# A change to a kernel

A Trainium2 kernel in raw Bass. Each change is traced through the code before it is run; then its result is given, and at the end why.

## The inputs

From the reference program:

~~~python
kernel_name = 'mk_prb_d2_jaxref_r8_84cf0d'
~~~

The reference program's inputs, by name, type and shape:

~~~text
L0_attn_x: float32 [8, 256, 128]
L0_attn_Wq: float32 [128, 128]
L0_attn_Wk: float32 [128, 128]
L0_attn_Wv: float32 [128, 128]
L0_attn_Wo: float32 [128, 128]
L0_attn_bo: float32 [128]
L0_attn_planes_T: float32 [8, 32]
L0_attn_protos_T: float32 [4, 16]
L0_attn_logit_temp: float32 []
L0_ffn_router_w: float32 [128, 8]
L0_ffn_router_b: float32 [8]
L0_ffn_w1: float32 [8, 128, 1024]
L0_ffn_b1: float32 [8, 1024]
L0_ffn_w2: float32 [8, 512, 128]
L0_ffn_b2: float32 [8, 128]
L1_attn_W_q: float32 [128, 128]
L1_attn_W_k: float32 [128, 128]
L1_attn_W_v: float32 [128, 128]
L1_attn_W_b: float32 [128, 4]
L1_attn_conv_w_q: float32 [128, 4]
L1_attn_conv_w_k: float32 [128, 4]
L1_attn_conv_w_v: float32 [128, 4]
L1_attn_fir_short_w: float32 [4, 32, 3]
L1_attn_fir_long_w: float32 [4, 32, 31]
L1_attn_W_fuse1: float32 [512, 256]
L1_attn_b_fuse1: float32 [256]
L1_attn_W_fuse2: float32 [256, 16]
L1_attn_b_fuse2: float32 [16]
L1_attn_others_log_tau: float32 [4]
L1_attn_norm_w: float32 [32]
L1_attn_W_o: float32 [128, 128]
L1_ffn_router_kernel_DE: float32 [128, 8]
L1_ffn_kernel_gating_EDF: float32 [8, 128, 256]
L1_ffn_kernel_up_EDF: float32 [8, 128, 256]
L1_ffn_kernel_down_EFD: float32 [8, 256, 128]
~~~

## The kernel

This version passes the check below. Parts that the changes do not touch are left out, as marked.

~~~python
import numpy as np
import concourse.bass as bass
from concourse import mybir
from contextlib import ExitStack
F32 = mybir.dt.float32
BF16 = mybir.dt.bfloat16
I32 = mybir.dt.int32
ALU = mybir.AluOpType
ACT = mybir.ActivationFunctionType
AX = mybir.AxisListType.X
NT = 16
NB = 8
T = 2048
EPS = 1e-5
NTL = (23, 39)
ISQ8 = 1.0 / float(np.sqrt(np.float32(8.0)))
class Waits:
    def __init__(self, e):
        self.e = e
        self.past = {}
    def wait_ge(self, event, more=None):
        sem, value = event if more is None else (event, more)
        if value > self.past.get(id(sem), 0):
            self.past[id(sem)] = value
            self.e.wait_ge(sem, value)
    def wait_all(self, events):
        for event in events:
            self.wait_ge(event)
class Count:
    def __init__(self, sem):
        self.sem = sem
        self.n = 0
    def after(self, instruction):
        instruction.then_inc(self.sem, 1)
        self.n += 1
        return (self.sem, self.n)
    @property
    def last(self):
        return (self.sem, self.n)
class Fills:
    def __init__(self, filled, drained):
        self.filled, self.drained = filled, drained
        self.count = [0] * 8
        self.holder = [None] * 8
        self.of, self.before = {}, {}
    def plan(self, step, *banks):
        k = banks[0]
        self.count[k] += 1
        self.of[step] = (k, self.count[k])
        self.before[step] = {self.holder[b]: 0 for b in banks if self.holder[b] is not None}
        for b in banks:
            self.holder[b] = step
    def bank(self, step):
        return self.of[step][0]
    def free(self, step):
        return [self.empty(s) for s in self.before[step]]
    def full(self, step):
        k, n = self.of[step]
        return (self.filled[k], n)
    def empty(self, step):
        k, n = self.of[step]
        return (self.drained[k], n)
def merged(lists):
    order = []
    for k, steps in enumerate(lists):
        for i, s in enumerate(steps):
            order.append(((i + 0.5) / len(steps), k, i, s))
    order.sort(key=lambda x: x[:3])
    return [s for _, _, _, s in order]
def weighted(steps, weight, others):
    total = sum(weight(s) for s in steps)
    res, seen, k = [], 0.0, 0
    for s in steps:
        res.append(s)
        seen += weight(s)
        while k < len(others) and (k + 1) * total <= seen * len(others) + 1e-9 * total:
            res.append(others[k])
            k += 1
    return res + others[k:]
def pipelined(steps, n):
    lags = [lag for _, lag in steps]
    return [(name, m - lag) for m in range(n + max(lags)) for name, lag in steps if 0 <= m - lag < n]
LATE = {"DVE1": {}, "ACT1": {}, "DVE2": {}, "ACT2": {}}
PLAN = {"fir": (("vh",), ("sub", 12)), "ffn": (("qq",), ("r0", 4, 1)), "gates": (16, 31, 36), "width": (11, 11, 11), "lags": (4, 2, 3, 1),
        "weights": {"gr": 0.5, "sub": 1.0, "bi": 0.5, "bo": 0.5, "r0": 0.5, "r1": 0.5, "r2": 0.5}}
def late(order, places):
    return [s for _, _, s in sorted((i + places.get(s[0], 0) + 0.5 * (s[0] in places), i, s) for i, s in enumerate(order))]
def order_one():
    attn = [("proj", 0), ("ds", 0)]
    for a in range(NB + 1):
        c = a - 1
        if a < NB:
            attn += [("lmm", a, 0), ("kv", a)]
        if a == 0:
            attn += [("experts", 0)] + [("scatter", n) for n in range(12)]
        if c >= 0:
            attn += [("bucket", c)]
        if a < NB:
            attn += [("exp", a, 0)]
        if c >= 0:
            attn += [("turn", c), ("sc", c, 0)]
        if a < NB:
            attn += [("lmm", a, 1)]
            if a % 2 == 0:
                attn += [("q", a // 2, 0), ("q", a // 2, 1)]
        if a == 0:
            attn += [("bias", 0)]
        if c >= 0:
            attn += [("sc", c, 1)]
        if a < NB:
            attn += [("exp", a, 1)]
        if c >= 0:
            attn += [("mt", c)]
        if a < NB:
            attn += [("fin", a, 0)]
        if a == 0:
            attn += [("scatter", n) for n in range(12, NT)] + [("bias", 1)]
        if c >= 0:
            attn += [("pair", c, 0)]
        if a + 1 < NB:
            attn += [("proj", a + 1)]
        if c >= 0:
            attn += [("pair", c, 1), ("av", c, 0), ("half", c, 0)]
        if a < NB:
            attn += [("fin", a, 1)]
        if a == 0:
            attn += [("bias", 2)]
        if c >= 0:
            attn += [("av", c, 1), ("half", c, 1), ("norm", c)]
    ffn = pipelined((("g0", 2), ("h0", 1), ("t0", 2), ("x0", 0), ("y0", 2)), NTL[0])
    lo, hi = attn.index(("lmm", 1, 0)) + 1, attn.index(("bucket", NB - 1))
    b = NB - 1
    last = [("bucket", b), ("turn", b), ("sc", b, 0), ("sc", b, 1), ("wc", 0), ("mt", b), ("wc", 1), ("pair", b, 0), ("wc", 2), ("ln1", 0), ("pair", b, 1), ("rt", 1, 0),
            ("ln1", 1), ("av", b, 0), ("rt", 1, 1), ("av", b, 1), ("ln1", 2), ("half", b, 0), ("half", b, 1), ("rt", 1, 2), ("norm", b),
            ("ln1", 3), ("rt", 1, 3)]
    return attn[:lo] + merged([attn[lo:hi], ffn]) + [("weights1",), ("diag",)] + [("back0", n) for n in range(NT)] + last
class Pool:
    def __init__(self, units):
        self.units = {u: -1 for u in units}
    def take(self, at, until, n):
        order = sorted(self.units, key=lambda u: (max(self.units[u], -1), u))[:n]
        assert all(self.units[u] < at for u in order), (at, self.units)
        for u in order:
            self.units[u] = until
        return order
def order_two():
    A = [("pj", 1, 0), ("ds", 1)] + [("scatter1", n) for n in range(2 * NT)] + [("pj", 1, c) for c in range(1, 4)]
# ... lines 148 to 155 left out
    fin = [[("fin", u, c) for c in range(2)] for u in range(2)]
    for m, (at, width) in enumerate(zip(PLAN["gates"], PLAN["width"])):
# ... lines 158 to 160 left out
    def spread(lo, hi, steps):
        a, b = A.index(lo) + 1, A.index(hi)
        A[a:b] = merged([A[a:b], steps])
    A[A.index(("pj", 2, 3)) + 1:A.index(("pj", 2, 3)) + 1] = [("stack", c) for c in range(2)]
    fir = []
    for c in range(4):
        fir += [("fl", c, q) for q in range(4)] + [("fs", c)] + ([("stack", c + 2)] if c < 2 else [])
    spread(*PLAN["fir"], fir)
    ffn = pipelined(tuple(zip(("y1", "g1", "t1", "h1"), PLAN["lags"])) + (("x1", 0),), NTL[1])
    lo, hi = A.index(PLAN["ffn"][0]) + 1, A.index(PLAN["ffn"][1])
    weights = PLAN["weights"]
    backs = [("back1", i) for i in range(2 * NT)]
    return A[:lo] + weighted(A[lo:hi], lambda s: weights.get(s[0], 0), ffn) + merged([A[hi:] + last, backs])
def plan_banks(psum, one, two):
# ... lines 175 to 178 left out
    at = {s: i for i, s in enumerate(one)}
    wide, single = Pool([(0, 1), (2, 3), (4, 5)]), Pool([(6,), (7,)])
    def small(step, s):
        psum.plan(step, *single.take(at[s], at[s], 1)[0])
    for s in one:
# ... lines 184 to 187 left out
        elif s[0] in ("lmm", "sc", "pair"):
# ... lines 189 to 191 left out
            small(s, s)
            psum.plan(("wo", s[1]), 13 - psum.bank(s))
            single.units[(13 - psum.bank(s),)] = at[s]
        elif s[0] in ("kv", "q", "bucket", "turn", "mt", "av", "half", "h0"):
            small(s, s)
        elif s[0] == "g0":
            a, g = wide.take(at[s], at[("y0", s[1])], 1)[0]
            psum.plan(("f0a", s[1]), a)
            psum.plan(("f0g", s[1]), g)
        elif s[0] == "t0":
            psum.plan(s, psum.bank(("f0g", s[1])))
        elif s[0] == "y0":
            psum.plan(s, psum.bank(("f0a", s[1])))
        elif s[0] in ("ln1", "ds", "wc"):
            small(s, s)
        elif s == ("rt", 1, 0):
            psum.plan(("rt", 1), *wide.take(at[s], at[("rt", 1, 3)], 1)[0])
    ring, wide, expert = 0, 0, 0
    for s in two:
# ... lines 211 to 216 left out
        elif s[0] in ("pj", "gr", "hid", "lg", "fin", "h1", "fs"):
            psum.plan(s, ring % 3)
            ring += 1
        elif s[0] in ("bi", "bo", "r1") or (s[0] == "r0" and s[1]):
# ... lines 221 to 230 left out
        elif s[0] == "g1":
            psum.plan(s, 4 + expert % 3)
            expert += 1
        elif s[0] in ("t1", "y1"):
            psum.plan(s, psum.bank(("g1", s[1])))
def build(nc, io, out):
    ctx = ExitStack()
    with ctx:
        def sem(name):
            return ctx.enter_context(nc.semaphore(name))
        def sb(name, shape, dt=F32):
            return ctx.enter_context(nc.sbuf_tensor(name, shape, dt))
        ONE, TWO = order_one(), order_two()
        ps = ctx.enter_context(nc.psum_tensor("ps", [128, 4096], F32))
        psum = Fills([sem(f"filled{i}") for i in range(8)], [sem(f"drained{i}") for i in range(8)])
        plan_banks(psum, ONE, TWO)
        def bank(step):
            return ps[:, 512 * psum.bank(step):512 * psum.bank(step) + 512]
        def unit(step):
            return ps[:, 512 * psum.bank(step):512 * psum.bank(step) + 1024]
        def s_full(step):
            return psum.filled[psum.bank(step)]
        def s_empty(step):
            return psum.drained[psum.bank(step)]
        X = sb("X", [128, NT, 128])
        XT = sb("XT", [128, NB, 259])
        ident = sb("ident", [128, 128])
# ... lines 258 to 263 left out
        ohT = sb("ohT", [128, 40], BF16)
        small = sb("small", [128, 1885])
        KV1 = sb("KV1", [128, 768])
        BIGN = 45526
        BIG = sb("BIG", [128, BIGN])
        cursor, scur = [0], [0]
        def take(n):
            a = cursor[0]
            cursor[0] += n
            assert cursor[0] <= BIGN, cursor
            return BIG[:, a:a + n]
        def tiny(n):
            a = scur[0]
            scur[0] += n
            assert scur[0] <= 1885
            return small[:, a:a + n]
# ... lines 280 to 289 left out
        wo1 = take(128)
        TH2 = [take(512) for _ in range(2)]
        SS = [take(512) for _ in range(2)]
        ST = [take(512) for _ in range(2)]
        XS = [take(128) for _ in range(4)]
        XsT = [take(128) for _ in range(2)]
        YS = [take(128) for _ in range(3)]
        ZR = take(512)
        GA = [ZR[:, 128 * k:128 * k + 128] for k in range(4)]
        shared = cursor[0]
        W1 = take(8 * 1024)
        W2r = take(8 * 4 * 128)
        wqT, wkv, wkN, woT = take(128), take(256), take(128), take(128)
        BPl, PB, PBd = take(512), take(512), take(128)
        WqP = take(256).rearrange("p (u n) -> p u n", u=2)
        bo_b, rw = take(128), take(8)
        b12w = take(1152)
        b12f = b12w[0:24, :]
        b12z = take(576)
        b12 = b12z.bitcast(BF16)
        bpart = take(192)[0:24, :].bitcast(BF16)
        QT = take(2 * T).rearrange("p (u t) -> p u t", u=2)
        KV = take(NT * 256).rearrange("p (n c) -> p n c", n=NT)
        TH = take(1024).rearrange("p (g t) -> p g t", g=4)
        P = [take(2048) for _ in range(3)]
# ... lines 315 to 317 left out
        BV = [take(16 * 9 + 24) for _ in range(2)]
        bz = [take(512).rearrange("p (u q s) -> p u q s", u=2, q=2) for _ in range(2)]
        EX = take(4096)
        ET = [EX[:, 1024 * k:1024 * k + 1024] for k in range(4)]
        AT, ATT = b12w[:, 0:256], b12w[:, 256:512]
        Wproj = take(512)
        XN0 = EX[:, 2048:4096].rearrange("p (n d) -> p n d", n=NT)
        cursor[0] = shared
        WGUf, WDNf = take(8 * 512), take(8 * 2 * 128)
        WGU = WGUf.rearrange("p (e n) -> p e n", e=8)
        WDN = WDNf.rearrange("p (e j n) -> p e j n", e=8, j=2)
        VPf = take(8 * 287)
        VP = VPf.rearrange("p (b t) -> p b t", b=8)
        DC = VPf[:, 0:1536].rearrange("p (w k n) -> p w k n", w=3, k=4)
        Vh = take(2048)
        WC = Vh[:, 0:1536].rearrange("p (w k n) -> p w k n", w=3, k=4)
        VBh = take(2048)
        XN1 = VBh.rearrange("p (n d) -> p n d", n=NT)
        KQT = take(4096)
        KNh = take(2048)
        LT = take(2048)
        TT = take(2048)
        early = cursor[0]
        STK = [take(4 * 574).rearrange("p (i x) -> p i x", i=4) for _ in range(2)]
        TMP = take(2048)
        FS, FL, DEL = take(2048), take(2048), take(2048)
        LG = take(1024).rearrange("p (i g n) -> p i g n", i=4, g=8)
        SG = take(128).rearrange("p (i n) -> p i n", i=4)
        cursor[0] = early
        HID = take(4096).rearrange("p (m t) -> p m t", m=2)
# ... lines 348 to 356 left out
        lg, oh, oh2, oh1, ex8 = (tiny(128).rearrange("p (n e) -> p n e", n=NT) for _ in range(5))
        l2 = oh
        mx8, m8b, m2 = tiny(16), tiny(16), tiny(16)
        pos, posi, exi, exf = tiny(32), tiny(32).bitcast(I32), tiny(40).bitcast(I32), tiny(40)
        MX = [tiny(64) for _ in range(2)]
# ... lines 362 to 368 left out
        S = KV1[:, 0:256].rearrange("p (b k) -> p b k", b=8)
        Rr = KV1[:, 256:512].rearrange("p (b k) -> p b k", b=8)
        Ur = KV1[:, 512:768].rearrange("p (b k) -> p b k", b=8)
        def v3(a):
            return a.rearrange("p (c k) -> p c k", k=32)
        def c4(a):
            return a.rearrange("p (b n k) -> p b n k", b=8, n=8)
        def fv(a):
            return a.rearrange("p (b t) -> p b t", b=8)
        def b4(a):
            return a.rearrange("p (b k) -> p b k", b=4)
        def bc_last(ap, n):
            return ap.rearrange("p (n o) -> p n o", o=1).to_broadcast([128, ap.shape[1], n])
        def bc_mid(ap, n):
            return ap.rearrange("p (o e) -> p o e", o=1).to_broadcast([128, n, ap.shape[1]])
        def last4(ap, n):
            return ap.rearrange("p b (n o) -> p b n o", o=1).to_broadcast([128, 8, 2, n])
        def tokens(n):
            o = 3 + 128 * (n % 2)
            return XT[:, n // 2, o:o + 128]
        def part(a, m):
            return fv(a)[:, :, 64 * m:64 * m + 64]
        def part4(a, m):
            return c4(a)[:, :, 2 * m:2 * m + 2, :]
# ... lines 393 to 399 left out
        def gate_views(m):
            lv = LGv[:, :, 2 * m:2 * m + 2, :]
            return lv, lv[:, :, :, 0:3], [lv[:, :, :, 8 + k] for k in range(4)]
        def blocks(i, w):
            v = DEL[:, 32 * i:32 * i + 1]
            return bass.AP(v.tensor, v.offset, [list(v.ap[0]), [528, 2], [1024, 2], [1, w]])
        d_x = [sem(f"d_x{c}") for c in range(4)]
        d_c, d_wa, d_w0, d_w1, d_w3, d_w2 = (sem("d_" + n) for n in ("c", "wa", "w0", "w1", "w3", "w2"))
        C_ALL, WA_ALL, W0_ALL, W1_ALL, W3_ALL, W2_ALL = 32, 80, 64, 48, 16 * 18, 48
        d_zero = [sem(f"d_zero{i}") for i in range(2)]
        ZERO_ALL = [16 * 6, 16 * 10]
        d_scat = [sem(f"d_scatter{i}") for i in range(2)]
        SCAT_ALL = [16 * 16, 16 * 32]
        d_xs = [sem(f"d_xs{k}") for k in range(4)]
        d_ys = [sem(f"d_ys{k}") for k in range(3)]
        d_ga = [sem(f"d_ga{k}") for k in range(4)]
        d_back = [sem(f"d_back{b}") for b in range(NB)]
        d_out = sem("d_out")
        d_stack = [sem(f"d_stack{k}") for k in range(2)]
        def ys_stored(n):
            return [(d_ys[k], 16 * ((n - k + 2) // 3)) for k in range(3)]
# ... lines 421 to 424 left out
        oh_ready, pos_ready, ex_ready = sem("oh_ready"), sem("pos_ready"), sem("ex_ready")
# ... lines 426 to 441 left out
        def _(e):
# ... lines 443 to 446 left out
            def clear(L):
                rows = XSd[L].rearrange("(n p) d -> p n d", p=128)
                w.wait_ge(pool_made, ZERO)
                for n in range(0, NTL[L], 4):
                    k = min(4, NTL[L] - n)
                    e.dma_start(rows[:, n:n + k, :], ZR[:, 0:128 * k].rearrange("p (n d) -> p n d", n=k)).then_inc(d_zero[L], 16)
            clear(0)
            w.wait_ge(d_w0, W0_ALL)
            e.dma_start(W1.rearrange("p (e n) -> p e n", e=8), io["w1"].rearrange("e p n -> p e n")).then_inc(d_w1, 16)
            e.dma_start(b12f, io["b12"]).then_inc(d_w1, 16)
            e.dma_start(W2r.rearrange("p (e j n) -> p e j n", e=8, j=4), io["w2"].rearrange("e (j p) n -> p e j n", p=128)).then_inc(d_w1, 16)
            e.dma_start(wqkv1, io["wqkv1"].rearrange("w p n -> p w n")).then_inc(d_w3, 16)
            e.dma_start(wb1, io["wb1"]).then_inc(d_w3, 16)
# ... lines 460 to 474 left out
            e.dma_start(wf2, io["wf2"].rearrange("(k p) n -> p k n", p=128)).then_inc(d_w3, 16)
            e.dma_start(wo1, io["wo1"]).then_inc(d_w3, 16)
            clear(1)
            def fetch(L, j):
                J = j + NTL[0] * L
                w.wait_ge(d_scat[L], SCAT_ALL[L])
                if J >= 4:
                    w.wait_ge(psum.full(("h0", J - 4) if J - 4 < NTL[0] else ("h1", J - 4 - NTL[0])))
                e.dma_start(XS[J % 4], XSd[L][128 * j:128 * j + 128, :]).then_inc(d_xs[J % 4], 16)
            def store(L, j):
                J = j + NTL[0] * L
                w.wait_ge(psum.empty(("y1" if L else "y0", j)))
                e.dma_start(YSd[L][128 * j:128 * j + 128, :], YS[J % 3]).then_inc(d_ys[J % 3], 16)
            for s in ONE:
                if s[0] == "x0":
                    fetch(0, s[1])
                elif s[0] == "y0":
                    store(0, s[1])
                elif s[0] == "weights1":
                    w.wait_ge(psum.full(("y0", NTL[0] - 1)))
                    e.dma_start(WGU[:, :, 0:256], io["wg"].rearrange("e p n -> p e n")).then_inc(d_w2, 16)
                    e.dma_start(WGU[:, :, 256:512], io["wu"].rearrange("e p n -> p e n")).then_inc(d_w2, 16)
                    e.dma_start(WDN, io["wd"].rearrange("e (j p) n -> p e j n", p=128)).then_inc(d_w2, 16)
            for s in TWO:
                if s[0] == "stack":
                    c = s[1]
                    w.wait_ge(pad_ready, 1)
                    w.wait_ge(psum.empty(("pj", 2, c)))
                    if c >= 2:
                        w.wait_ge(psum.full(("fs", c - 2)))
                    for i in range(4):
                        for k in range(4):
# ... lines 507 to 519 left out
        def _(e):
            w = Waits(e)
            reg = {}
            def layernorm(name, c, base):
                step = (name, c)
                for j in range(4):
                    w.wait_ge(xn_ready, base + 4 * c + j + 1)
                    if j == 0:
                        w.wait_ge(d_c, C_ALL)
                        w.wait_all(psum.free(step))
                    src = (XN1 if base else XN0)[:, 4 * c + j, :]
                    t = e.transpose(bank(step)[:, 128 * j:128 * j + 128], src, ident[:, :])
                t.then_inc(s_full(step), 1)
            def router(L, weights, name, chunks):
                step = ("rt", L)
                for c in chunks:
                    if c == 0:
                        w.wait_all(psum.free(step))
                    w.wait_ge(psum.empty((name, c)))
                    for i in range(4 * c, 4 * c + 4):
                        t = e.matmul(bank(step)[:, 8 * i:8 * i + 8], tokens(i), weights, start=True, stop=True)
                if c == 3:
                    t.then_inc(s_full(step), 1)
            def dispatch(L):
                step = ("ds", L)
                w.wait_ge(pool_made, UT)
                w.wait_all(psum.free(step))
                w.wait_ge(oh_ready, L + 1)
                e.matmul(bank(step)[:, 0:128], UTb[:, :], OHb[:, :], start=True, stop=True)
                e.matmul(bank(step)[:, 128:256], onesb[:, :], OHb[:, :], start=True, stop=True).then_inc(s_full(step), 1)
# ... lines 550 to 559 left out
            def sorted_in(step, J):
                w.wait_ge(d_xs[J % 4], 16 * (J // 4 + 1))
                w.wait_all(psum.free(step))
                e.transpose(bank(step)[:, 0:128], XS[J % 4], ident[:, :]).then_inc(s_full(step), 1)
            for s in ONE:
# ... lines 565 to 684 left out
                    t.then_inc(s_full(step), 1)
                elif k == "h0":
                    sorted_in(s, s[1])
                elif k == "g0":
                    j = s[1]
                    w.wait_ge(ex_ready, 1)
                    w.wait_ge(d_w1, W1_ALL)
                    w.wait_ge(bias_ready, 3)
                    w.wait_ge(psum.empty(("h0", j)))
                    reg[j] = e.value_load(exi[0:1, j:j + 1], min_val=0, max_val=7)
                    for step, o in ((("f0a", j), 0), (("f0g", j), 512)):
                        w.wait_all(psum.free(step))
                        e.matmul(bank(step)[:, :], XsT[j % 2], W1[:, bass.ds(reg[j] * 1024 + o, 512)], start=True, stop=False)
                        e.matmul(bank(step)[:, :], ohT[:, j:j + 1].to_broadcast([128, 128]), b12[:, o:o + 512],
                                 start=False, stop=True).then_inc(s_full(step), 1)
                elif k == "t0":
                    j = s[1]
                    w.wait_ge(psum.empty(("f0a", j)))
                    w.wait_all(psum.free(s))
                    for i in range(4):
                        t = e.transpose(bank(s)[:, 128 * i:128 * i + 128], SS[j % 2][:, 128 * i:128 * i + 128], ident[:, :])
                    t.then_inc(s_full(s), 1)
                elif k == "y0":
                    j = s[1]
                    w.wait_ge(psum.empty(("t0", j)))
                    w.wait_all(psum.free(s))
                    for i in range(4):
                        e.matmul(bank(s)[:, 0:128], ST[j % 2][:, 128 * i:128 * i + 128], W2r[:, bass.ds(reg[j] * 512 + 128 * i, 128)],
                                 start=(i == 0), stop=False)
                    e.matmul(bank(s)[:, 0:128], ohT[:, j:j + 1].to_broadcast([128, 128]), b12[:, 1024:1152],
                             start=False, stop=True).then_inc(s_full(s), 1)
                elif k == "ds":
                    dispatch(0)
                elif k == "wc":
                    w.wait_ge(diag_ready, s[1] + 1)
                    w.wait_ge(pool_made, UNIT)
                    w.wait_all(psum.free(s))
                    e.matmul(bank(s), one_col.to_broadcast([128, 128]), DC[:, s[1], :, :], start=True, stop=True).then_inc(s_full(s), 1)
                elif k == "ln1":
                    layernorm("ln1", s[1], 16)
# ... lines 725 to 727 left out
            def products(step, u, parts, n):
                for b in range(4):
                    for h in range(4):
                        r = slice(32 * h, 32 * h + 32)
                        for k, (lhs, rhs) in enumerate(parts):
                            t = e.matmul(bank(step)[r, 32 * b:32 * b + 32], c4(lhs)[r, 4 * u + b, n, :], rhs[r, 4 * u + b, :],
                                         start=(k == 0), stop=(k == len(parts) - 1))
                t.then_inc(s_full(step), 1)
            for s in TWO:
# ... lines 737 to 849 left out
                    t.then_inc(s_full(s), 1)
                elif k == "h1":
                    sorted_in(s, NTL[0] + s[1])
                elif k == "g1":
                    j = s[1]
                    w.wait_ge(ex_ready, 2)
                    w.wait_ge(d_w2, W2_ALL)
                    w.wait_ge(psum.empty(("h1", j)))
                    w.wait_all(psum.free(s))
                    reg[j] = e.value_load(exi[0:1, j:j + 1], min_val=0, max_val=7)
                    e.matmul(bank(s)[:, :], XsT[(NTL[0] + j) % 2], WGUf[:, bass.ds(reg[j] * 512, 512)], start=True, stop=True).then_inc(s_full(s), 1)
                elif k == "t1":
                    j = s[1]
                    w.wait_all(psum.free(s))
                    for i in range(2):
                        t = e.transpose(bank(s)[:, 128 * i:128 * i + 128], SS[(NTL[0] + j) % 2][:, 128 * i:128 * i + 128], ident[:, :])
                    t.then_inc(s_full(s), 1)
                elif k == "y1":
                    j = s[1]
                    st = ST[(NTL[0] + j) % 2]
                    w.wait_all(psum.free(s))
                    e.matmul(bank(s)[:, 256:384], st[:, 0:128], WDNf[:, bass.ds(reg[j] * 256, 128)], start=True, stop=False)
                    e.matmul(bank(s)[:, 256:384], st[:, 128:256], WDNf[:, bass.ds(reg[j] * 256 + 128, 128)],
                             start=False, stop=True).then_inc(s_full(s), 1)
        @block.vector
        def _(e):
# ... lines 876 to 878 left out
            def settle():
                w.wait_ge(own.last)
            def to_heads(dst, src):
                return e.transpose(dst, src)
            def moments(c):
                for i in range(4 * c, 4 * c + 4):
                    st = own.after(e.bn_stats(st6[:, i, :], X[:, i, :]))
                w.wait_ge(st)
                for i in range(4 * c, 4 * c + 4):
                    own.after(e.bn_aggr(mv[:, i, :], st6[:, i, :]))
                settle()
                e.tensor_scalar(rs[:, 4 * c:4 * c + 4], mv[:, 4 * c:4 * c + 4, 1], EPS, None, ALU.add).then_inc(moments_ready, 1)
            def normalise(XN, c):
                for i in range(4 * c, 4 * c + 4):
                    e.tensor_scalar(XN[:, i, :], X[:, i, :], mv[:, i, 0:1], rs[:, i:i + 1], ALU.subtract, ALU.mult).then_inc(xn_ready, 1)
            def first_max(src, m, dst):
                own.after(e.tensor_reduce(m, src, AX, ALU.max))
                settle()
                own.after(e.tensor_tensor(dst, src, bc_last(m, 8), ALU.is_equal))
                settle()
                own.after(e.tensor_tensor(dst, dst, bc_mid(wdesc, NT), ALU.mult))
                settle()
                own.after(e.tensor_reduce(m8b, dst, AX, ALU.max))
                settle()
                own.after(e.tensor_tensor(dst, dst, bc_last(m8b, 8), ALU.is_equal))
                settle()
            def count(L, masks):
                OHe = KV1[:, 0:128]
                if L == 0:
                    own.after(e.tensor_copy(en(OHe), masks[0]))
                else:
                    own.after(e.tensor_tensor(en(OHe), masks[0], masks[1], ALU.add))
                settle()
                e.tensor_copy(OHb[:, :], OHe).then_inc(oh_ready, 1)
# ... lines 913 to 940 left out
            def experts(L):
                ntl = NTL[L]
                CM, end = KV1[:, 384:768], exf[:, 8:16]
                v = CM[:, 0:8 * ntl].rearrange("p (j e) -> p j e", e=8)
                own.after(e.tensor_tensor(v, bc_mid(end, ntl), bc_last(jio[:, 0:ntl], 8), ALU.is_le))
                settle()
                own.after(e.tensor_reduce(exf[:, 0:ntl], v, AX, ALU.add))
                settle()
                own.after(e.tensor_scalar(exf[:, 0:ntl], exf[:, 0:ntl], 7.0, None, ALU.min))
                settle()
                e.tensor_copy(exi[:, 0:ntl], exf[:, 0:ntl])
                e.tensor_scalar(ohT[:, 0:ntl], exf[:, 0:ntl], cst[:, 256:257], None, ALU.is_equal).then_inc(ex_ready, 1)
# ... lines 953 to 973 left out
            w.wait_ge(psum.full(step))
            e.tensor_tensor(lg, bank(step)[:, 0:128].rearrange("p (n e) -> p n e", n=NT), bc_mid(rb_b, NT), ALU.add).then_inc(s_empty(step), 1)
            w.wait_ge(d_c, C_ALL)
            w.wait_ge(psum.empty(step))
            first_max(lg, mx8, oh)
            count(0, [oh])
            def sorted_out(s, J, cols):
                w.wait_ge(psum.full(s))
                if J >= 3:
                    w.wait_ge(d_ys[J % 3], 16 * (J // 3))
                e.tensor_copy(YS[J % 3], bank(s)[:, cols:cols + 128]).then_inc(s_empty(s), 1)
            def back(idx, n, weight):
                w.wait_ge(d_ga[idx % 4], 16 * (idx // 4 + 1))
                if n in xw:
                    w.wait_ge(xw[n])
                e.scalar_tensor_tensor(X[:, n, :], GA[idx % 4], weight[:, n:n + 1], X[:, n, :], ALU.mult, ALU.add).then_inc(back_done, 1)
                xw[n] = (back_done, idx + 1)
            for s in late(ONE, LATE["DVE1"]):
# ... lines 992 to 1074 left out
                elif k == "bias":
# ... lines 1076 to 1078 left out
                    w.wait_ge(pool_made, B120)
                    w.wait_ge(d_w1, W1_ALL)
                    if c == 0:
                        w.wait_ge(d_w0, W0_ALL)
                        with_bo = own.after(e.tensor_tensor(b12f[:, 1024:1152], b12f[:, 1024:1152], bo_b[0:24, :], ALU.add))
                    w.wait_ge(with_bo)
                    if c:
                        w.wait_ge(bias_ready, c)
# ... lines 1087 to 1100 left out
                elif k == "g0":
                    j = s[1]
                    step = ("f0a", j)
                    w.wait_ge(psum.empty(("f0g", j)))
                    if j >= 2:
                        w.wait_ge(psum.full(("t0", j - 2)))
                    e.scalar_tensor_tensor(SS[j % 2], TH2[j % 2], 1.0, bank(step)[:, :], ALU.add, ALU.mult).then_inc(s_empty(step), 1)
                elif k == "y0":
                    sorted_out(s, s[1], 0)
                elif k == "diag":
                    w.wait_ge(psum.full(("y0", NTL[0] - 1)))
                    w.wait_ge(d_w3, W3_ALL)
                    for v in range(3):
                        e.tensor_tensor(DC[:, v, :, :], ident[:, :].rearrange("p (o n) -> p o n", o=1).to_broadcast([128, 4, 128]),
# ... lines 1115 to 1148 left out
            for s in late(TWO, LATE["DVE2"]):
# ... lines 1150 to 1367 left out
                elif k == "g1":
                    j = s[1]
                    J = NTL[0] + j
                    th, ss = TH2[J % 2], SS[J % 2]
                    w.wait_ge(tanh1_ready, j + 1)
                    own.after(e.scalar_tensor_tensor(th[:, 256:512], th[:, 0:256], 1.0, bank(s)[:, 0:256], ALU.add, ALU.mult))
                    if j >= 2:
                        w.wait_ge(psum.full(("t1", j - 2)))
                    settle()
                    e.tensor_tensor(ss[:, 0:256], th[:, 256:512], bank(s)[:, 256:512], ALU.mult).then_inc(s_empty(s), 1)
                elif k == "y1":
# ... lines 1379 to 1384 left out
        def _(e):
# ... lines 1386 to 1401 left out
            def transposed(step, c):
                w.wait_ge(psum.full(step))
                e.activation(XT[:, 2 * c:2 * c + 2, 3:259], bank(step).rearrange("p (b t) -> p b t", b=2), ACT.Copy).then_inc(s_empty(step), 1)
            def sorted_in(s, J):
                w.wait_ge(psum.full(s))
                if J >= 2:
                    j = J - 2
                    w.wait_ge(psum.full(("f0g", j) if j < NTL[0] else ("g1", j - NTL[0])))
                e.activation(XsT[J % 2], bank(s)[:, 0:128], ACT.Copy).then_inc(s_empty(s), 1)
            for c in range(4):
                transposed(("ln0", c), c)
            w.wait_ge(d_wa, WA_ALL)
            e.activation(isc[:, 0:1], lt_b, ACT.Exp).then_inc(isc_ready, 1)
            step = ("wp",)
            w.wait_ge(psum.full(step))
            e.activation(Wproj.rearrange("p (g q n) -> p q g n", g=4, q=4), bank(step).rearrange("p (q g n) -> p q g n", q=4, g=4), ACT.Copy).then_inc(s_empty(step), 1)
            for s in late(ONE, LATE["ACT1"]):
                k = s[0]
# ... lines 1420 to 1466 left out
                elif k == "norm":
                    w.wait_ge(psum.full(s))
                    if s[1]:
                        w.wait_ge(psum.full(("wo", s[1] - 1)))
                    e.activation(ATT, bank(s)[:, 0:256], ACT.Copy).then_inc(s_empty(s), 1)
                elif k == "h0":
                    sorted_in(s, s[1])
                elif k == "g0":
# ... lines 1475 to 1477 left out
                    if j >= 2:
                        w.wait_ge(psum.empty(("f0a", j - 2)))
                    e.activation(TH2[j % 2], bank(step)[:, :], ACT.Tanh, scale=0.5).then_inc(s_empty(step), 1)
                elif k == "t0":
                    j = s[1]
                    w.wait_ge(psum.full(s))
                    if j >= 2:
                        w.wait_ge(psum.full(("y0", j - 2)))
                    e.activation(ST[j % 2], bank(s)[:, :], ACT.Copy, scale=0.5).then_inc(s_empty(s), 1)
                elif k == "ln1":
                    transposed(s, s[1])
            w.wait_ge(d_w3, W3_ALL)
            e.activation(itau, lth, ACT.Exp).then_inc(itau_exp, 1)
            for s in late(TWO, LATE["ACT2"]):
# ... lines 1492 to 1554 left out
                elif k == "g1":
                    j = s[1]
                    J = NTL[0] + j
                    w.wait_ge(psum.full(s))
                    if j >= 2:
                        w.wait_ge(psum.empty(("g1", j - 2)))
                    e.activation(TH2[J % 2][:, 0:256], bank(s)[:, 0:256], ACT.Tanh, scale=0.5).then_inc(tanh1_ready, 1)
                elif k == "t1":
                    j = s[1]
                    J = NTL[0] + j
                    w.wait_ge(psum.full(s))
                    if j >= 2:
                        w.wait_ge(psum.full(("y1", j - 2)))
                    e.activation(ST[J % 2][:, 0:256], bank(s)[:, 0:256], ACT.Copy, scale=0.5).then_inc(s_empty(s), 1)
        @block.gpsimd
        def _(e):
            w = Waits(e)
# ... lines 1572 to 1575 left out
            e.memset(b12z, 0.0).then_inc(pool_made, 1)
            w.wait_ge(d_c, C_ALL)
            e.tensor_copy(UTb[:, :], cst[:, 280:408]).then_inc(pool_made, 1)
            for s in BV:
# ... lines 1580 to 1589 left out
            def scatter(L, k, n, xn):
                e.indirect_dma_start(XSd[L], bass.IndirectOffsetOnAxis(ap=posi[:, 16 * k + n:16 * k + n + 1], axis=0),
                                     xn[:, n, :], None).then_inc(d_scat[L], 16)
            def gather(L, idx, k, n):
                for event in ys_stored(NTL[0] + NTL[1]):
                    w.wait_ge(event)
                w.wait_ge(back_done, idx - 3)
                e.indirect_dma_start(GA[idx % 4], None, YSd[L],
                                     bass.IndirectOffsetOnAxis(ap=posi[:, 16 * k + n:16 * k + n + 1], axis=0)).then_inc(d_ga[idx % 4], 16)
# ... lines 1599 to 1650 left out
def kernel(**inputs):
# ... lines 1652 to 1679 left out
    a["b12"] = _np.tile(_np.concatenate([g["L0_ffn_b1"], g["L0_ffn_b2"]], axis=1), (3, 1))
# ... lines 1681 to 1687 left out
    a["nw"] = _np.tile(g["L1_attn_norm_w"], 4).reshape(128, 1)
# ... lines 1689 to 1716 left out
    arrays, io = {}, {}
    for name, v in a.items():
        v = _np.ascontiguousarray(v)
        arrays[f"in_{name}"] = v
        io[name] = nc.dram_tensor(f"in_{name}", v.shape, _mybir.dt.from_np(v.dtype), kind="ExternalInput").ap()
    for name, n in (("xs0", 23), ("ys0", 23), ("xs1", 39), ("ys1", 39)):
        io[name] = nc.dram_tensor(name, (128 * n, 128), _mybir.dt.float32, kind="Internal").ap()
    out = nc.dram_tensor("out_0", (2048, 128), _mybir.dt.float32, kind="ExternalOutput").ap()
# ... lines 1725 to 1728 left out
~~~

## The check

Each version is built for the chip and then run in the instruction-level simulator with its race detector on. The run must end, and the outputs must be finite and agree with the reference within bounds. A version can fail by a data race, a semaphore race, a deadlock, NaN or inf, wrong values, a read of memory that it has not written, or a refusal by the build. The simulator fills memory that was never written with NaN and refuses most reads of bytes that still belong to an earlier tile.

## Change 1, to the kernel above

~~~diff
--- before.py
+++ after.py
@@ -13,6 +13,7 @@
 T = 2048
 EPS = 1e-5
 NTL = (23, 39)
+NWT = 4
 ISQ8 = 1.0 / float(np.sqrt(np.float32(8.0)))
 class Waits:
     def __init__(self, e):
@@ -81,7 +82,7 @@
     lags = [lag for _, lag in steps]
     return [(name, m - lag) for m in range(n + max(lags)) for name, lag in steps if 0 <= m - lag < n]
 LATE = {"DVE1": {}, "ACT1": {}, "DVE2": {}, "ACT2": {}}
-PLAN = {"fir": (("vh",), ("sub", 12)), "ffn": (("qq",), ("r0", 4, 1)), "gates": (16, 31, 36), "width": (11, 11, 11), "lags": (4, 2, 3, 1),
+PLAN = {"fir": (("vh",), ("sub", 12)), "ffn": (("qq",), ("r1", 4, 1)), "gates": (16, 31, 36), "width": (11, 11, 11), "lags0": (3, 2, 1), "lags": (3, 2, 1),
         "weights": {"gr": 0.5, "sub": 1.0, "bi": 0.5, "bo": 0.5, "r0": 0.5, "r1": 0.5, "r2": 0.5}}
 def late(order, places):
     return [s for _, _, s in sorted((i + places.get(s[0], 0) + 0.5 * (s[0] in places), i, s) for i, s in enumerate(order))]
@@ -127,7 +128,7 @@
             attn += [("bias", 2)]
         if c >= 0:
             attn += [("av", c, 1), ("half", c, 1), ("norm", c)]
-    ffn = pipelined((("g0", 2), ("h0", 1), ("t0", 2), ("x0", 0), ("y0", 2)), NTL[0])
+    ffn = pipelined(tuple(zip(("y0", "g0", "h0"), PLAN["lags0"])) + (("x0", 0),), NTL[0])
     lo, hi = attn.index(("lmm", 1, 0)) + 1, attn.index(("bucket", NB - 1))
     b = NB - 1
     last = [("bucket", b), ("turn", b), ("sc", b, 0), ("sc", b, 1), ("wc", 0), ("mt", b), ("wc", 1), ("pair", b, 0), ("wc", 2), ("ln1", 0), ("pair", b, 1), ("rt", 1, 0),
@@ -166,7 +167,7 @@
     for c in range(4):
         fir += [("fl", c, q) for q in range(4)] + [("fs", c)] + ([("stack", c + 2)] if c < 2 else [])
     spread(*PLAN["fir"], fir)
-    ffn = pipelined(tuple(zip(("y1", "g1", "t1", "h1"), PLAN["lags"])) + (("x1", 0),), NTL[1])
+    ffn = pipelined(tuple(zip(("y1", "g1", "h1"), PLAN["lags"])) + (("x1", 0),), NTL[1])
     lo, hi = A.index(PLAN["ffn"][0]) + 1, A.index(PLAN["ffn"][1])
     weights = PLAN["weights"]
     backs = [("back1", i) for i in range(2 * NT)]
@@ -192,16 +193,12 @@
             small(s, s)
             psum.plan(("wo", s[1]), 13 - psum.bank(s))
             single.units[(13 - psum.bank(s),)] = at[s]
-        elif s[0] in ("kv", "q", "bucket", "turn", "mt", "av", "half", "h0"):
+        elif s[0] in ("kv", "q", "bucket", "turn", "mt", "av", "half", "h0", "y0"):
             small(s, s)
         elif s[0] == "g0":
-            a, g = wide.take(at[s], at[("y0", s[1])], 1)[0]
+            a, g = wide.take(at[s], at[s], 1)[0]
             psum.plan(("f0a", s[1]), a)
             psum.plan(("f0g", s[1]), g)
-        elif s[0] == "t0":
-            psum.plan(s, psum.bank(("f0g", s[1])))
-        elif s[0] == "y0":
-            psum.plan(s, psum.bank(("f0a", s[1])))
         elif s[0] in ("ln1", "ds", "wc"):
             small(s, s)
         elif s == ("rt", 1, 0):
@@ -231,7 +228,7 @@
         elif s[0] == "g1":
             psum.plan(s, 4 + expert % 3)
             expert += 1
-        elif s[0] in ("t1", "y1"):
+        elif s[0] == "y1":
             psum.plan(s, psum.bank(("g1", s[1])))
 def build(nc, io, out):
     ctx = ExitStack()
@@ -248,6 +245,8 @@
             return ps[:, 512 * psum.bank(step):512 * psum.bank(step) + 512]
         def unit(step):
             return ps[:, 512 * psum.bank(step):512 * psum.bank(step) + 1024]
+        def first_done(J):
+            return psum.full(("f0a", J) if J < NTL[0] else ("g1", J - NTL[0]))
         def s_full(step):
             return psum.filled[psum.bank(step)]
         def s_empty(step):
@@ -290,14 +289,13 @@
         wo1 = take(128)
         TH2 = [take(512) for _ in range(2)]
         SS = [take(512) for _ in range(2)]
-        ST = [take(512) for _ in range(2)]
         XS = [take(128) for _ in range(4)]
         XsT = [take(128) for _ in range(2)]
         YS = [take(128) for _ in range(3)]
+        WT = [take(1024) for _ in range(NWT)]
         ZR = take(512)
         GA = [ZR[:, 128 * k:128 * k + 128] for k in range(4)]
         shared = cursor[0]
-        W1 = take(8 * 1024)
         W2r = take(8 * 4 * 128)
         wqT, wkv, wkN, woT = take(128), take(256), take(128), take(128)
         BPl, PB, PBd = take(512), take(512), take(128)
@@ -323,8 +321,7 @@
         Wproj = take(512)
         XN0 = EX[:, 2048:4096].rearrange("p (n d) -> p n d", n=NT)
         cursor[0] = shared
-        WGUf, WDNf = take(8 * 512), take(8 * 2 * 128)
-        WGU = WGUf.rearrange("p (e n) -> p e n", e=8)
+        WDNf = take(8 * 2 * 128)
         WDN = WDNf.rearrange("p (e j n) -> p e j n", e=8, j=2)
         VPf = take(8 * 287)
         VP = VPf.rearrange("p (b t) -> p b t", b=8)
@@ -405,12 +402,17 @@
             return bass.AP(v.tensor, v.offset, [list(v.ap[0]), [528, 2], [1024, 2], [1, w]])
         d_x = [sem(f"d_x{c}") for c in range(4)]
         d_c, d_wa, d_w0, d_w1, d_w3, d_w2 = (sem("d_" + n) for n in ("c", "wa", "w0", "w1", "w3", "w2"))
-        C_ALL, WA_ALL, W0_ALL, W1_ALL, W3_ALL, W2_ALL = 32, 80, 64, 48, 16 * 18, 48
+        C_ALL, WA_ALL, W0_ALL, W1_ALL, W3_ALL, W2_ALL = 32, 80, 64, 32, 16 * 18, 16
         d_zero = [sem(f"d_zero{i}") for i in range(2)]
         ZERO_ALL = [16 * 6, 16 * 10]
         d_scat = [sem(f"d_scatter{i}") for i in range(2)]
         SCAT_ALL = [16 * 16, 16 * 32]
         d_xs = [sem(f"d_xs{k}") for k in range(4)]
+        d_wt = [sem(f"d_wt{k}") for k in range(NWT)]
+        wt_count, wt_here = [0] * NWT, {}
+        for J in range(sum(NTL)):
+            wt_count[J % NWT] += 16 if J < NTL[0] else 32
+            wt_here[J] = (d_wt[J % NWT], wt_count[J % NWT])
         d_ys = [sem(f"d_ys{k}") for k in range(3)]
         d_ga = [sem(f"d_ga{k}") for k in range(4)]
         d_back = [sem(f"d_back{b}") for b in range(NB)]
@@ -452,7 +454,6 @@
                     e.dma_start(rows[:, n:n + k, :], ZR[:, 0:128 * k].rearrange("p (n d) -> p n d", n=k)).then_inc(d_zero[L], 16)
             clear(0)
             w.wait_ge(d_w0, W0_ALL)
-            e.dma_start(W1.rearrange("p (e n) -> p e n", e=8), io["w1"].rearrange("e p n -> p e n")).then_inc(d_w1, 16)
             e.dma_start(b12f, io["b12"]).then_inc(d_w1, 16)
             e.dma_start(W2r.rearrange("p (e j n) -> p e j n", e=8, j=4), io["w2"].rearrange("e (j p) n -> p e j n", p=128)).then_inc(d_w1, 16)
             e.dma_start(wqkv1, io["wqkv1"].rearrange("w p n -> p w n")).then_inc(d_w3, 16)
@@ -475,7 +476,16 @@
             e.dma_start(wf2, io["wf2"].rearrange("(k p) n -> p k n", p=128)).then_inc(d_w3, 16)
             e.dma_start(wo1, io["wo1"]).then_inc(d_w3, 16)
             clear(1)
+            def weights(L, j):
+                J = j + NTL[0] * L
+                w.wait_ge(ex_ready, L + 1)
+                if J >= NWT:
+                    w.wait_ge(first_done(J - NWT))
+                x = e.value_load(exi[0:1, j:j + 1], min_val=0, max_val=7)
+                for o, n, name in ((0, 1024, "w1"),) if L == 0 else ((0, 256, "wg"), (256, 256, "wu")):
+                    e.dma_start(WT[J % NWT][:, o:o + n], io[name][bass.ds(x, 1), :, :].rearrange("e p n -> p (e n)")).then_inc(d_wt[J % NWT], 16)
             def fetch(L, j):
+                weights(L, j)
                 J = j + NTL[0] * L
                 w.wait_ge(d_scat[L], SCAT_ALL[L])
                 if J >= 4:
@@ -492,8 +502,6 @@
                     store(0, s[1])
                 elif s[0] == "weights1":
                     w.wait_ge(psum.full(("y0", NTL[0] - 1)))
-                    e.dma_start(WGU[:, :, 0:256], io["wg"].rearrange("e p n -> p e n")).then_inc(d_w2, 16)
-                    e.dma_start(WGU[:, :, 256:512], io["wu"].rearrange("e p n -> p e n")).then_inc(d_w2, 16)
                     e.dma_start(WDN, io["wd"].rearrange("e (j p) n -> p e j n", p=128)).then_inc(d_w2, 16)
             for s in TWO:
                 if s[0] == "stack":
@@ -685,31 +693,27 @@
                     t.then_inc(s_full(step), 1)
                 elif k == "h0":
                     sorted_in(s, s[1])
+                    w.wait_ge(ex_ready, 1)
+                    reg[s[1]] = e.value_load(exi[0:1, s[1]:s[1] + 1], min_val=0, max_val=7)
                 elif k == "g0":
                     j = s[1]
-                    w.wait_ge(ex_ready, 1)
                     w.wait_ge(d_w1, W1_ALL)
                     w.wait_ge(bias_ready, 3)
                     w.wait_ge(psum.empty(("h0", j)))
-                    reg[j] = e.value_load(exi[0:1, j:j + 1], min_val=0, max_val=7)
-                    for step, o in ((("f0a", j), 0), (("f0g", j), 512)):
+                    w.wait_ge(wt_here[j])
+                    for step, o in ((("f0g", j), 512), (("f0a", j), 0)):
                         w.wait_all(psum.free(step))
-                        e.matmul(bank(step)[:, :], XsT[j % 2], W1[:, bass.ds(reg[j] * 1024 + o, 512)], start=True, stop=False)
-                        e.matmul(bank(step)[:, :], ohT[:, j:j + 1].to_broadcast([128, 128]), b12[:, o:o + 512],
-                                 start=False, stop=True).then_inc(s_full(step), 1)
-                elif k == "t0":
+                        for i in range(0, 512, 128):
+                            part_ = bank(step)[:, i:i + 128]
+                            e.matmul(part_, WT[j % NWT][:, o + i:o + i + 128], XsT[j % 2], start=True, stop=False)
+                            t = e.matmul(part_, b12[:, o + i:o + i + 128], ohT[:, j:j + 1].to_broadcast([128, 128]), start=False, stop=True)
+                        t.then_inc(s_full(step), 1)
+                elif k == "y0":
                     j = s[1]
                     w.wait_ge(psum.empty(("f0a", j)))
                     w.wait_all(psum.free(s))
                     for i in range(4):
-                        t = e.transpose(bank(s)[:, 128 * i:128 * i + 128], SS[j % 2][:, 128 * i:128 * i + 128], ident[:, :])
-                    t.then_inc(s_full(s), 1)
-                elif k == "y0":
-                    j = s[1]
-                    w.wait_ge(psum.empty(("t0", j)))
-                    w.wait_all(psum.free(s))
-                    for i in range(4):
-                        e.matmul(bank(s)[:, 0:128], ST[j % 2][:, 128 * i:128 * i + 128], W2r[:, bass.ds(reg[j] * 512 + 128 * i, 128)],
+                        e.matmul(bank(s)[:, 0:128], SS[j % 2][:, 128 * i:128 * i + 128], W2r[:, bass.ds(reg[j] * 512 + 128 * i, 128)],
                                  start=(i == 0), stop=False)
                     e.matmul(bank(s)[:, 0:128], ohT[:, j:j + 1].to_broadcast([128, 128]), b12[:, 1024:1152],
                              start=False, stop=True).then_inc(s_full(s), 1)
@@ -850,23 +854,20 @@
                     t.then_inc(s_full(s), 1)
                 elif k == "h1":
                     sorted_in(s, NTL[0] + s[1])
+                    w.wait_ge(ex_ready, 2)
+                    reg[s[1]] = e.value_load(exi[0:1, s[1]:s[1] + 1], min_val=0, max_val=7)
                 elif k == "g1":
                     j = s[1]
-                    w.wait_ge(ex_ready, 2)
                     w.wait_ge(d_w2, W2_ALL)
                     w.wait_ge(psum.empty(("h1", j)))
-                    w.wait_all(psum.free(s))
-                    reg[j] = e.value_load(exi[0:1, j:j + 1], min_val=0, max_val=7)
-                    e.matmul(bank(s)[:, :], XsT[(NTL[0] + j) % 2], WGUf[:, bass.ds(reg[j] * 512, 512)], start=True, stop=True).then_inc(s_full(s), 1)
-                elif k == "t1":
-                    j = s[1]
-                    w.wait_all(psum.free(s))
-                    for i in range(2):
-                        t = e.transpose(bank(s)[:, 128 * i:128 * i + 128], SS[(NTL[0] + j) % 2][:, 128 * i:128 * i + 128], ident[:, :])
+                    w.wait_ge(wt_here[NTL[0] + j])
+                    w.wait_all(psum.free(s))
+                    for i in range(0, 512, 128):
+                        t = e.matmul(bank(s)[:, i:i + 128], WT[(NTL[0] + j) % NWT][:, i:i + 128], XsT[(NTL[0] + j) % 2], start=True, stop=True)
                     t.then_inc(s_full(s), 1)
                 elif k == "y1":
                     j = s[1]
-                    st = ST[(NTL[0] + j) % 2]
+                    st = SS[(NTL[0] + j) % 2]
                     w.wait_all(psum.free(s))
                     e.matmul(bank(s)[:, 256:384], st[:, 0:128], WDNf[:, bass.ds(reg[j] * 256, 128)], start=True, stop=False)
                     e.matmul(bank(s)[:, 256:384], st[:, 128:256], WDNf[:, bass.ds(reg[j] * 256 + 128, 128)],
@@ -981,7 +982,7 @@
                 w.wait_ge(psum.full(s))
                 if J >= 3:
                     w.wait_ge(d_ys[J % 3], 16 * (J // 3))
-                e.tensor_copy(YS[J % 3], bank(s)[:, cols:cols + 128]).then_inc(s_empty(s), 1)
+                e.tensor_scalar(YS[J % 3], bank(s)[:, cols:cols + 128], 0.5, None, ALU.mult).then_inc(s_empty(s), 1)
             def back(idx, n, weight):
                 w.wait_ge(d_ga[idx % 4], 16 * (idx // 4 + 1))
                 if n in xw:
@@ -1080,7 +1081,9 @@
                     w.wait_ge(d_w1, W1_ALL)
                     if c == 0:
                         w.wait_ge(d_w0, W0_ALL)
-                        with_bo = own.after(e.tensor_tensor(b12f[:, 1024:1152], b12f[:, 1024:1152], bo_b[0:24, :], ALU.add))
+                        own.after(e.tensor_tensor(b12f[:, 1024:1152], b12f[:, 1024:1152], bo_b[0:24, :], ALU.add))
+                        settle()
+                        with_bo = own.after(e.tensor_scalar(b12f[:, 1024:1152], b12f[:, 1024:1152], 2.0, None, ALU.mult))
                     w.wait_ge(with_bo)
                     if c:
                         w.wait_ge(bias_ready, c)
@@ -1103,7 +1106,7 @@
                     step = ("f0a", j)
                     w.wait_ge(psum.empty(("f0g", j)))
                     if j >= 2:
-                        w.wait_ge(psum.full(("t0", j - 2)))
+                        w.wait_ge(psum.full(("y0", j - 2)))
                     e.scalar_tensor_tensor(SS[j % 2], TH2[j % 2], 1.0, bank(step)[:, :], ALU.add, ALU.mult).then_inc(s_empty(step), 1)
                 elif k == "y0":
                     sorted_out(s, s[1], 0)
@@ -1372,7 +1375,7 @@
                     w.wait_ge(tanh1_ready, j + 1)
                     own.after(e.scalar_tensor_tensor(th[:, 256:512], th[:, 0:256], 1.0, bank(s)[:, 0:256], ALU.add, ALU.mult))
                     if j >= 2:
-                        w.wait_ge(psum.full(("t1", j - 2)))
+                        w.wait_ge(psum.full(("y1", j - 2)))
                     settle()
                     e.tensor_tensor(ss[:, 0:256], th[:, 256:512], bank(s)[:, 256:512], ALU.mult).then_inc(s_empty(s), 1)
                 elif k == "y1":
@@ -1406,7 +1409,7 @@
                 w.wait_ge(psum.full(s))
                 if J >= 2:
                     j = J - 2
-                    w.wait_ge(psum.full(("f0g", j) if j < NTL[0] else ("g1", j - NTL[0])))
+                    w.wait_ge(first_done(j))
                 e.activation(XsT[J % 2], bank(s)[:, 0:128], ACT.Copy).then_inc(s_empty(s), 1)
             for c in range(4):
                 transposed(("ln0", c), c)
@@ -1478,12 +1481,6 @@
                     if j >= 2:
                         w.wait_ge(psum.empty(("f0a", j - 2)))
                     e.activation(TH2[j % 2], bank(step)[:, :], ACT.Tanh, scale=0.5).then_inc(s_empty(step), 1)
-                elif k == "t0":
-                    j = s[1]
-                    w.wait_ge(psum.full(s))
-                    if j >= 2:
-                        w.wait_ge(psum.full(("y0", j - 2)))
-                    e.activation(ST[j % 2], bank(s)[:, :], ACT.Copy, scale=0.5).then_inc(s_empty(s), 1)
                 elif k == "ln1":
                     transposed(s, s[1])
             w.wait_ge(d_w3, W3_ALL)
@@ -1559,13 +1556,6 @@
                     if j >= 2:
                         w.wait_ge(psum.empty(("g1", j - 2)))
                     e.activation(TH2[J % 2][:, 0:256], bank(s)[:, 0:256], ACT.Tanh, scale=0.5).then_inc(tanh1_ready, 1)
-                elif k == "t1":
-                    j = s[1]
-                    J = NTL[0] + j
-                    w.wait_ge(psum.full(s))
-                    if j >= 2:
-                        w.wait_ge(psum.full(("y1", j - 2)))
-                    e.activation(ST[J % 2][:, 0:256], bank(s)[:, 0:256], ACT.Copy, scale=0.5).then_inc(s_empty(s), 1)
         @block.gpsimd
         def _(e):
             w = Waits(e)
~~~

### Trace

1. Hunks in diff order.
   - `NWT = 4` is added.
   - `PLAN` gains `lags0`, shortens `lags` and moves the end of `ffn`.
   - `order_one` and `order_two` drop `t0` and `t1`, and their pipelines change.
   - `plan_banks`: `y0` moves to the single banks 6 and 7, the `g0` unit is released at once, and `t0`/`t1` are gone.
   - `first_done(J)` is new.
   - `ST`, `W1` and `WGU` are removed and `WT` (4 x 1024) is added.
   - `W1_ALL` becomes 32 and `W2_ALL` 16. `d_wt` and `wt_here` are new.
   - SP: the bulk loads of w1, wg and wu go; `weights(L, j)` is called from `fetch`.
   - PE: `value_load` moves to h0/h1. g0 and g1 compute the transposed product, f0g now before f0a. `y0` and `y1` read `SS`.
   - DVE: `YS` is scaled by 0.5, the second bias is doubled, and the `SS` guards wait for y0/y1.
   - ACT: `sorted_in` uses `first_done`, and the `t0`/`t1` copies go.

2. Order. With lags (3, 2, 1) and x0 at 0, trip m issues y0(m-3), g0(m-2), h0(m-1), x0(m). At m=2: g0(0), h0(1), x0(2). At m=10: y0(7), g0(8), h0(9), x0(10). At m=25, the last: y0(22). Every producer precedes its consumer in this list. Layer 1 has the same shape and ends at m=41 with y1(38).

3. Banks. Does y1(j) get planned before its bank is taken again? g1(j) uses 4 + j%3, and g1(j+3) comes at m=j+5, while y1(j) is at m=j+3. For y1, `before` names g1(j), so `psum.free` waits for the DVE drain that follows the last write of SS. For layer 0, the next holder of a wide unit waits for the drains of both f0a and f0g, so releasing the unit early in the plan is covered. y0 takes bank 6 or 7 after its previous holder. Part of `plan_banks` is left out; these printed branches are enough.

4. Load counts. d_w1 now has b12f and W2r, 2 x 16 = 32. d_w2 has WDN only, 16. Both constants match.

5. `WT` slots. `wt_here`: J=0 gives slot 0 at 16; J=22 is slot 2, its sixth use (2,6,10,14,18,22), value 96. J=23 is slot 3: five uses of layer 0 (3,7,11,15,19) give 80, plus 32 makes 112. The refill for J waits `first_done(J - NWT)`; J=23 waits for f0a(19), the last reader of slot 3. Two DMAs share the semaphore within one J, but PE waits for their full sum and the next J's pair is held by `first_done`. No partial count passes.

6. `exi` read on SP. `weights` waits `ex_ready` at L+1 before `value_load`. The layer 1 rewrite comes after y0(22), which depends on the weights DMA of J=22, so the layer 0 reads are behind it.

7. Orientation. A matmul gives `lhsT.T @ rhs`. WT slice [in, hidden] with XsT [in, token] gives [hidden, token]; the bias lhsT b12 slice [128, 128] with the broadcast ohT column adds b1 per hidden row. SS then has hidden on partitions, the right stationary operand for `W2r` rows 128i. The four column groups of one bank are each opened and closed before the next opens, so clearing the bits, which the Trainium skill's PSUM page says touches bits and not data, loses nothing.

8. Scale. The removed 0.5 on ST reappears on YS. The bias columns 1024:1152 are doubled after `settle()`, so 2·(b2+bo)·0.5 restores the old value. In layer 1 the factor is likewise moved to the output; the caller in y1 is among the omitted lines. `YS` keeps fp32 and PSUM is a legal VectorE input.

9. SS reuse. DVE g0(j) overwrites SS[j%2] after full y0(j-2), its last reader. g1(0) has J=23 and uses slot 1, last read by y0(21); DVE has already waited for full y0(22) in `diag`. That is covered. XsT[J%2] is rewritten after `first_done(J-2)`, the later of the two layer 0 groups, which suits the new PE order.

10. Does every reader of f0a follow the swap? PE now runs `for step, o in ((("f0g", j), 512), (("f0a", j), 0))`: four pairs into the f0g bank, increment of its filled semaphore, then `psum.free` of f0a, then four pairs into the f0a bank and its increment. Formerly f0a was written first, so a full f0g implied a complete f0a, because matmuls complete in program order.

11. The reader is DVE g0: `w.wait_ge(psum.empty(("f0g", j)))`, then for j >= 2 `w.wait_ge(psum.full(("y0", j - 2)))`, then `scalar_tensor_tensor(SS[j % 2], TH2[j % 2], 1.0, bank(step)[:, :], ...)` with step ("f0a", j). No wait for full f0a(j) stands there. The drained f0g comes from ACT's tanh, which needs its source full. The three lines that open ACT's g0 are left out and untouched; its `s_empty(step)` must be that of f0g, since DVE increments f0a's. Tanh reads only the f0g bank, so it needs nothing from f0a.

12. Could another edge order it? Take j=0: DVE has only empty f0g(0). ACT reaches h0(1), where `first_done` would apply only from J=2, after g0(0) in its list. At j=8, the y0(6) wait covers PE work issued before g0(8); `sorted_in` for h0(8) looked at f0a(6). At j=22, the last tile, the newest wait is y0(20). `Waits` drops only waits already met, and filled[bank of f0a] is waited for by nobody on DVE for this fill. So the PE writes of f0a(j) and the DVE read of the same bank are unordered in all 23 tiles. The PSUM page also makes TensorE writing and VectorE reading one bank at once a collision.

13. Weighing. The sums, counts, slots and scales close. What remains is the f0a bank, unordered on every schedule from tile 0, even if tanh happens to last longer than the eight matmuls. A possible stale value would be its consequence, and the detector should report the unordered pair first. The forecast is a data race between the PE matmuls of f0a and the DVE gate product; the one reservation is the unseen opening of ACT's g0.

Verdict before the run: it fails with a data race (chance of passing: 8 in 100).

### Result

The version failed with a data race.

~~~text
PsumBankConflict: PSUM bank conflict (core 0): DVE READ(ps) and the earlier PE WRITE(ps) both use PSUM bank 2, partitions 0-31, and nothing orders them: the earlier instruction is PE instruction #142 and engine DVE is only synchronized with PE instructions through #134.
Prior Instruction I-1602 :  PE Matmult out=[dt.float32@ps_set+1408:[[4096, 128], [1, 128]]] in=[dt.bfloat16@ohT_set:[[40, 128], [0, 128]], dt.bfloat16@BIG_set+34952:[[91052, 128], [1, 128]]] start_tensor_calc=False stop_tensor_calc=True tile_size=(128, 128) tile_position=(0, 0)  update:S[filled2]++1
Current Instruction I-8133 : DVE TensorScalarPtr wait:S[drained3]>=2 out=[dt.float32@BIG_set+3068:[[45526, 128], [1, 512]]] in=[dt.float32@BIG_set+2044:[[45526, 128], [1, 512]], 1, dt.float32@ps_set+1024:[[4096, 128], [1, 512]]] op0=AluOpType.add reverse0=False op1=AluOpType.mult reverse1=False apply_transpose=False is_tensor_scalar_addr=False is_scalar_tensor_tensor=True is_tensor_tensor_scan=False negate_second_output=False  update:S[drained2]++1
~~~

## Trying a fix

Steps 10 to 12 found it. PE #142, the closing bias matmul of f0a, writes bank 2 and increments filled2. DVE's `scalar_tensor_tensor` reads that bank after only drained3>=2, the f0g drain, so DVE is synchronized through #134. A repair must give DVE a wait for full f0a.

~~~diff
--- before.py
+++ after.py
@@ -1106,4 +1106,5 @@
                     step = ("f0a", j)
                     w.wait_ge(psum.empty(("f0g", j)))
+                    w.wait_ge(psum.full(step))
                     if j >= 2:
                         w.wait_ge(psum.full(("y0", j - 2)))
~~~

The wait covers all four f0a column groups; PE reaches them without needing DVE's product of the same tile, so no cycle arises. A second fault may be hidden: with `W1` gone, `WC` now spans offsets 4344 to 5880 past `shared`, over `woT` at 4608 to 4736. `wc` precedes `norm` of block 7, whose output product likely still reads `woT`. That overlap weighs heavily against a pass. Chance of passing: 36 in 100.

The patched version gave wrong values.

~~~text
output 0 (8, 256, 128): relative error 4.185e+01 (under 2e-2 is asked for); farthest at (7, 110, 118): -4771.587890625 for -2.059406280517578
~~~

### A second try, on top of the first

The first fault is gone: the bank conflict no longer appears, and wrong values that it hid show. The farthest is in sequence 7. Past `shared`, layer 1's `VPf` ends at 4344, so `WC` covers 4344 to 5880 and `XN1` 6392 to 8440. Removing `W1` moved layer 0's tiles down 8192, while removing `WGUf` moved layer 1's down only 4096. `WC` therefore covers `woT` (4608 to 4736), `BPl`, `PB` and `PBd`, and `XN1` covers part of `ATT`. `wc` runs before `pair`, `av` and `norm` of block 7, whose left-out lines likely still read those weights. Before the change `WC` lay inside `W2r`, finished by then. A repair must restore the 4096 lost columns between the two layouts; reserving them before `W2r` restores every old overlap from there on.

~~~diff
--- before.py
+++ after.py
@@ -297,4 +297,5 @@
         GA = [ZR[:, 128 * k:128 * k + 128] for k in range(4)]
         shared = cursor[0]
+        take(4096)
         W2r = take(8 * 4 * 128)
         wqT, wkv, wkN, woT = take(128), take(256), take(128), take(128)
~~~

Layer 0 needs 1024 + 8192 - 4096 - 4096 = 1024 columns fewer than before the change, so BIGN still suffices. `W2r` returns to 2048 columns past the start of `VPf`, and `WC` lies inside `W2r` again, so the old waits cover the overlaps. `WDN` and most of the early `DC` fall on reserved columns. What remains is a different numerical slip in left-out code, such as a `y1` output that misses the halving. Chance of passing: 87 in 100.

The patched version passed the check.

The run confirms the pair of edits, which cures both faults; `take(4096)` was not tested without the wait, and no chip ran it. It gives up 4096 columns of the space saved in layer 0's layout. Other orders or placements would do, despite "must". `WC` ends at 5880, 8 columns short of the end of `PBd`; it also covers `wkN` and part of `wkv`. "part of `ATT`" is all of it, "most of the early `DC`" is all, and `("wc", 2)` follows `("pair", b, 0)`. The readers in left-out lines were guessed.

## Why change 1 failed

The Trainium skill's tensor engine page says that matmuls complete in program order, so while f0a was issued first, a drained f0g implied a complete f0a. Its PSUM page makes a TensorE write overlapping a VectorE read of one bank a hardware error with wrong data, so a chip is exposed too (not run). The second fault's rule is that overlaid layouts are safe only where the earlier tile's last use is over; the old offsets ensured that.

The trace in hindsight. The forecast of a data race was right, by the right cause: steps 10 to 12 decided it. The result settles the doubt about ACT's unseen opening lines: nothing there orders f0a.

Step 13 is false in "What remains is the f0a bank": the sums that it names do close, but no layout sum was made, and the first try's run gave wrong values. That fault was hidden because the race stopped the run first. Only the wait was in place then; with the reserved columns added the patched version passes. Which overlapped tile spoiled the output no run shows.

Step 8 rested on y1's omitted lines; the pass bears it out. Step 12 is wrong that at j=22 the newest wait is y0(20): in trip m=24 y0(21) precedes g0(22), so DVE has already waited for full y0(21) in `sorted_out`. PE issues y0(21) before g0(22) too, so the pair stays unordered.

To carry over. When a change swaps the order in which PE fills two PSUM banks, check each reader that inferred one bank's completion from the other's semaphore. When buffers are removed from, added to or resized in overlaid layouts so that their tiles shift by unequal amounts, recompute which live buffers now overlap.
